# A change to a kernel

A Trainium2 kernel in raw Bass. Each change is traced through the code before it is run; then its result is given, and at the end why.

## The inputs

From the reference program:

~~~python
kernel_name = 'mk_seq_postln_d1_jaxref_r8_af30f6'
~~~

The reference program's inputs, by name, type and shape:

~~~text
L0_attn_x: float32 [2, 512, 256]
L0_attn_W_qkvz: float32 [256, 12288]
L0_attn_W_ba: float32 [256, 64]
L0_attn_conv_w: float32 [8192, 4]
L0_attn_dt_bias: float32 [32]
L0_attn_A_log: float32 [32]
L0_attn_norm_w: float32 [128]
L0_attn_W_out: float32 [4096, 256]
L0_ffn_Wr: float32 [256, 12]
L0_ffn_br: float32 [12]
L0_ffn_w1: float32 [12, 256, 640]
L0_ffn_b1: float32 [12, 640]
L0_ffn_w2: float32 [12, 640, 256]
L0_ffn_b2: float32 [12, 256]
L0_ffn_Wp1: float32 [256, 128]
L0_ffn_bp1: float32 [128]
L0_ffn_Wp2: float32 [128, 1]
L0_ffn_bp2: float32 [1]
~~~

## The kernel

This version passes the check below. Parts that the changes do not touch are left out, as marked.

~~~python
from contextlib import ExitStack
import concourse.bass as bass
from concourse import mybir
from concourse.alu_op_type import AluOpType as ALU
F32 = mybir.dt.float32
F16 = mybir.dt.float16
BF16 = mybir.dt.bfloat16
ACT = mybir.ActivationFunctionType
AX = mybir.AxisListType.X
P = 128
B, S, H = 2, 512, 256
NK, NV, D = 16, 32, 128
R = NV // NK
HT = H // P
M = B * S // P
CH = S // P
U = M * R
TAPS = 4
EPS = 1e-6
LN_EPS = 1e-5
LEVELS = 6
GATES = 6
BETA, NEG_GAMMA, GAMMA, KAPPA, TOTAL, LOGG = range(GATES)
E, TOPK, I = 12, 3, 640
IT = I // P
HP = H // 2
PARTS = [(0, 0), (0, 1), (1, 0)]
SCALE = 64.0
AHEAD = {"project": 2, "z": 1, "inverse": 1, "recur": 0}
def steps(stage, *items):
    return [(stage,) + item for item in items]
def convolve(t):
    return steps("project", ("proj", t), *(("tap", (t, j)) for j in range(1, TAPS)), ("silu", t))
def refine(half):
    return steps("inverse", *((s, g) for s in ("r0", "x1", "r1", "x2", "zT") for g in half))
def chain(stage, names, items):
    return steps(stage, *((name, x) for x in items for name in names))
GATE = chain("inverse", ["gate"], range(4))
INVERSE = chain("inverse", ["start"], range(2)) + [
    x for l in range(LEVELS) for s in ("y", "p", "turn") for x in chain("inverse", [s], [(l, 0), (l, 1)])]
RECUR = chain("recur", ["ks", "solve", "su"], range(CH))[1:]
WINDOWS = [
# ... lines 43 to 51 left out
    (steps("recur", ("power", 0)), 0.558, 0.575),
    (chain("inverse", ["aL"], range(4)), 0.204, 0.259),
    (convolve(0)[:1], 0.124, 0.156),
    (convolve(0)[1:], 0.232, 0.36),
    (convolve(1)[:1], 0.452, 0.484),
    (convolve(1)[1:], 0.484, 0.63),
    (refine((0, 1))[:4], 0.572, 0.646),
    (refine((0, 1))[4:], 0.646, 0.746),
    (refine((2, 3))[:4], 0.711, 0.783),
    (refine((2, 3))[4:], 0.784, 0.891),
    (chain("recur", ["weigh"], range(4)), 0.544, 0.744),
    (chain("recur", ["high"], range(4)), 0.582, 0.802),
    (chain("recur", ["tail"], range(4)), 0.624, 0.86),
    (chain("recur", ["output"], range(4)), 0.637, 0.963),
    (chain("z", ["z"], range(4)), 0.65, 0.885),
    (steps("project", ("tok", 0)), 0.556, 0.574),
# ... lines 68 to 77 left out
    (steps("recur", ("load", "out"), ("split", "out")), 0.135, 0.468),
# ... lines 79 to 83 left out
ORDER = ordered()
RINGS = {"fa": (0, 1), "fd": (2, 3, 4), "ba": (5, 6), "bd": (7,)}
def uses(ring, step, x):
# ... lines 87 to 96 left out
    if step == "start":
        return [("x0", x)] if ring == "fa" else []
    if step in ("y", "p"):
        return [(step,) + x] if ring == "fd" else []
    if step == "turn":
        return [("turn",) + x] if ring == "fa" else []
    if step in ("x1", "r1", "x2"):
        return [(step, x)] if ring == "fd" else []
    if step in ("r0", "zT"):
        return [(step, x)] if ring == "fa" else []
    if step in ("z", "solve"):
        return [(step, x)] if ring == "ba" else []
    if step == "ks":
        return [("ks", x)] if ring == "bd" else []
    if step == "su":
# ... lines 112 to 117 left out
def of_iteration(ring, n):
    return [(stage, use) for stage, step, x in ORDER if 0 <= n + AHEAD[stage] < NK for use in uses(ring, step, x)]
LISTS = {(ring, n): of_iteration(ring, n) for ring in RINGS for n in range(-2, NK)}
STARTS = {(ring, n): sum(len(LISTS[ring, i]) for i in range(-2, n)) for ring in RINGS for n in range(-2, NK)}
STAGE = {use: stage for ring in RINGS for stage, use in LISTS[ring, 1]}
def ordinal(ring, n, use):
    ahead = AHEAD[STAGE[use]]
    if isinstance(n, int):
        return STARTS[ring, n - ahead], LISTS[ring, n - ahead].index((STAGE[use], use))
    full = len(LISTS[ring, 1])
    return n * full + (STARTS[ring, 1] - (ahead + 1) * full), LISTS[ring, 1].index((STAGE[use], use))
def attention(nc, ins, y_tok, const, ones, bank):
    with ExitStack() as ctx:
        def sb(name, shape, dtype=F32):
            return ctx.enter_context(nc.sbuf_tensor(name, shape, dtype))
        def sem(name):
            return ctx.enter_context(nc.semaphore(name))
# ... lines 135 to 148 left out
        half = sb("half", [P, U])
        q_tok = sb("q_tok", [P, M, P])
        k_tok = sb("k_tok", [P, 2, M, P])
        v_tok = sb("v_tok", [P, 2, M, R, P])
        kT = sb("kT", [P, 2, M, P])
        qT = sb("qT", [P, M, P])
        work = sb("work", [P, 2, 4, P])
        qg, gl = work[:, 0], work[:, 1]
        IX = work
        qgT = sb("qgT", [P, 2, U, P])
        decay = sb("decay", [P, 2, 2, R, P])
        kkm = sb("kkm", [P, 2, 2, P])
        pT = sb("pT", [P, 2, U, P])
        aT = sb("aT", [P, U, P])
        aH = sb("aH", [P, U, P], F16)
        aL = sb("aL", [P, U, P], F16)
        ident16 = sb("ident16", [P, P], F16)
        minus16 = sb("minus16", [P, P], F16)
        X0 = sb("X0", [P, U, P], F16)
        Z0 = sb("Z0", [P, U, P], F16)
        Y = sb("Y", [P, 2, U // 2, P // 2], F16)
        res0 = Y[:].rearrange("p h u k -> p h (u k)").rearrange("p h (j d) -> p h j d", j=4)
        res1 = Y[:].bitcast(BF16).rearrange("p h u k -> p h (u k)").rearrange("p h (j d) -> p h j d", j=4)
        X1 = sb("X1", [P, 2, 4, P])
        Z = sb("Z", [P, U, P])
        zs = sb("zs", [P, U, P])
        kd = sb("kd", [P, 2, B, R, P])
        rh = sb("rh", [P, B, R, P])
        dl = sb("dl", [P, B, R, P])
        St = sb("St", [P, B, R, P])
# ... lines 179 to 190 left out
        ident, strict, upper, lower, first = (const[:, i] for i in range(5))
# ... lines 192 to 198 left out
        made, gate_step = sem("made"), sem("gate_step")
        fa_full, fa_evac, fd_full, fd_evac = map(sem, ("fa_full", "fa_evac", "fd_full", "fd_evac"))
        ba_full, ba_evac, bd_full, bd_evac = map(sem, ("ba_full", "ba_evac", "bd_full", "bd_evac"))
        gc_ready, tap_done, silu_done, sq_done = map(sem, ("gc_ready", "tap_done", "silu_done", "sq_done"))
        rs_ready, qg_ready, gl_ready, p_ready, z0_ready = map(sem, (
            "rs_ready", "qg_ready", "gl_ready", "p_ready", "z0_ready"))
        aL_ready, kd_ready, sq_out, sum_done, rso_ready, gated, kq_masked, aH_ready, ix_ready = map(sem, (
            "aL_ready", "kd_ready", "sq_out", "sum_done", "rso_ready", "gated", "kq_masked",
            "aH_ready", "ix_ready"))
        def fa(n, *use):
            before, k = ordinal("fa", n, use)
            return before + k
        def fd(n, *use):
            before, k = ordinal("fd", n, use)
            return before + k
        def ba(n, *use):
            before, k = ordinal("ba", n, use)
            return before + k
        def bd(n, *use):
            before, k = ordinal("bd", n, use)
            return before + k
        def place(ring, n, use):
            return bank[:, RINGS[ring][ordinal(ring, n, use)[1] % len(RINGS[ring])]]
        def fa_bank(n, *use):
            return place("fa", n, use)
        def fd_bank(n, *use):
            return place("fd", n, use)
        def ba_bank(n, *use):
            return place("ba", n, use)
        def bd_bank(n, *use):
            return place("bd", n, use)
        def half16(x):
            return x.bitcast(F16).rearrange("p (u t) -> p u t", u=8)
        def quads(x):
            return x.rearrange("p (a c) -> p a c", a=4)
        def run(eng, todo):
            def walk(n, par, known):
                for stage, step, arg in ORDER:
                    k = AHEAD[stage]
                    if (stage, step) in todo and (not known or 0 <= n + k < NK):
                        todo[stage, step](n + k, (par + k) % 2, arg)
            for n in (-2, -1, 0):
                walk(n, n % 2, True)
            with eng.Fori(0, (NK - 4) // 2) as i:
                walk(i * 2 + 1, 1, False)
                walk(i * 2 + 2, 0, False)
            for n in (NK - 3, NK - 2, NK - 1):
                walk(n, n % 2, True)
        with nc.Block() as block:
# ... lines 248 to 284 left out
            def _(pe):
# ... lines 286 to 293 left out
                def take_fa(n, *use):
                    return take("fa", fa_evac, n, use)
                def take_fd(n, *use):
                    return take("fd", fd_evac, n, use)
                def take_ba(n, *use):
                    return take("ba", ba_evac, n, use)
                def take_bd(n, *use):
                    return take("bd", bd_evac, n, use)
# ... lines 302 to 346 left out
                def turn_kq(n, par, _):
                    for name, rows, t in (("kT", k_tok[:, par], 1), ("qT", q_tok, 0)):
                        for h in range(2):
                            pe.wait_ge(fd_evac, fd(n, "tok", t, h) + 1)
                            out = take_fa(n, name, h)
                            for j in range(4):
                                last = turn(out[:, j * P:(j + 1) * P], rows[:, 4 * h + j], ident)
                            last.then_inc(fa_full, 1)
                def gate(n, par, g):
                    out = take_fa(n, "decay", g)
                    pe.wait_ge(gl_ready, 4 * n + g + 1)
                    for j in range(4):
                        last = mm(out[:, j * P:(j + 1) * P], gl[:, j], upper, start=True, stop=True)
                    last.then_inc(fa_full, 1)
                    out = take_fa(n, "qg", g)
                    pe.wait_ge(qg_ready, 4 * n + g + 1)
                    for j in range(4):
                        last = turn(out[:, j * P:(j + 1) * P], qg[:, j], ident)
                    last.then_inc(fa_full, 1)
                    out = take_fd(n, "kk", g)
                    pe.wait_ge(fa_evac, fa(n, "qT", g // 2) + 1)
                    for j in range(2):
                        m = 2 * g + j
                        mm(out[:, j * 2 * P:j * 2 * P + P], kT[:, par, m], kT[:, par, m], start=True, stop=True)
                        last = mm(out[:, j * 2 * P + P:(j + 1) * 2 * P], kT[:, par, m], qT[:, m],
                                  start=True, stop=True)
                    last.then_inc(fd_full, 1)
# ... lines 374 to 392 left out
                def p_level(n, par, lh):
                    l, h = lh
                    out = take_fd(n, "p", l, h)
                    pe.wait_ge(fd_evac, fd(n, "y", l, h) + 1)
                    if l:
                        pe.wait_ge(fa_evac, fa(n, "turn", l - 1, h) + 1)
                    for j in range(8):
                        last = mm(out[:, j * 64:(j + 1) * 64], Z0[:, 8 * h + j], Y[:, h, j], start=True, stop=True)
                    last.then_inc(fd_full, 1)
                def turn_level(n, par, lh):
                    l, h = lh
                    out = half16(take_fa(n, "turn", l, h))
                    pe.wait_ge(fd_evac, fd(n, "p", l, h) + 1)
                    for j in range(8):
                        last = turn(out[:, j], X0[:, 8 * h + j], ident16[:])
                    last.then_inc(fa_full, 1)
                def r0(n, par, g):
                    out = take_fa(n, "r0", g)
                    pe.wait_ge(aL_ready, 4 * n + g + 1)
                    for j in range(4):
                        u, at = 4 * g + j, slice(j * P, (j + 1) * P)
                        mm(out[:, at], aH[:, u], X0[:, u], start=True, stop=False)
                        mm(out[:, at], aL[:, u], X0[:, u], start=False, stop=False)
                        mm(out[:, at], ident16[:], X0[:, u], start=False, stop=False)
                        last = mm(out[:, at], minus16[:], ident16[:], start=False, stop=True)
                    last.then_inc(fa_full, 1)
                def step_x(n, g, name, res):
                    out = take_fd(n, name, g)
                    if name == "x1":
                        pe.wait_ge(fa_evac, fa(n, "r0", g) + 1)
                    else:
                        pe.wait_ge(fd_evac, fd(n, "r1", g) + 1)
                    for j in range(4):
                        last = mm(out[:, j * P:(j + 1) * P], Z0[:, 4 * g + j], res[:, g % 2, j], start=True, stop=True)
                    last.then_inc(fd_full, 1)
                def x1(n, par, g):
                    step_x(n, g, "x1", res0)
                def r1(n, par, g):
                    out = take_fd(n, "r1", g)
                    pe.wait_ge(fd_evac, fd(n, "x1", g) + 1)
                    for j in range(4):
                        last = mm(out[:, j * P:(j + 1) * P], aT[:, 4 * g + j], X1[:, g % 2, j], start=True, stop=True)
                    last.then_inc(fd_full, 1)
                def x2(n, par, g):
                    step_x(n, g, "x2", res1)
                def turn_z(n, par, g):
                    out = take_fa(n, "zT", g)
                    pe.wait_ge(fd_evac, fd(n, "x2", g) + 1)
                    for j in range(4):
                        last = turn(out[:, j * P:(j + 1) * P], X1[:, g % 2, j], ident)
                    last.then_inc(fa_full, 1)
                def z(n, par, i):
                    if i == 0:
                        pe.wait_ge(z_low, n + 1)
                    out = take_ba(n, "z", i)
                    for j in range(2):
                        m = 2 * i + j
                        for a in range(HT):
                            for k, (x, w) in enumerate(PARTS):
                                last = mm(out[:, j * 256:(j + 1) * 256], x16[:, x, a, m * P:(m + 1) * P], z16[:, w, a, :],
                                          start=(a == k == 0), stop=(a == HT - 1 and k == len(PARTS) - 1))
                    last.then_inc(ba_full, 1)
                def seqs(c):
                    return [(b, r, (b * CH + c) * R + r, slice((b * R + r) * P, (b * R + r + 1) * P))
                            for b in range(B) for r in range(R)]
                def ks(n, par, c):
                    out = take_bd(n, "ks", c)
                    for b in range(B):
                        last = mm(out[:, b * 2 * P:(b + 1) * 2 * P], kT[:, par, b * CH + c],
                                  St[:, b].rearrange("p r d -> p (r d)"), start=True, stop=True)
                    last.then_inc(bd_full, 1)
                    out = take_ba(n, "out", c)
                    for b, r, u, at in seqs(c):
                        mm(out[:, at], qgT[:, par, u], St[:, b, r], start=(b == r == 0), stop=False,
                           skip_group_check=True)
                def solve(n, par, c):
                    out = take_ba(n, "solve", c)
                    if c:
                        pe.wait_ge(bd_evac, bd(n, "ks", c) + 1)
                    else:
                        pe.wait_ge(fa_evac, fa(n, "zT", 3) + 1)
                    for b, r, u, at in seqs(c):
                        last = mm(out[:, at], Z[:, u], rh[:, b, r] if c else v_tok[:, par, b * CH + c, r],
                                  start=True, stop=True)
                    last.then_inc(ba_full, 1)
                def su(n, par, c):
                    if c < CH - 1:
                        out = take_bd(n, "su", c)
                        pe.wait_ge(kd_ready, (CH - 1) * n + c + 1)
                    pe.wait_ge(ba_evac, ba(n, "solve", c) + 1)
                    if c < CH - 1:
                        for b, r, u, at in seqs(c):
# ... lines 485 to 491 left out
                def tail(n, par, g):
# ... lines 493 to 497 left out
                    last.then_inc(ba_full, 1)
                def output(n, par, g):
                    if g == 0:
                        pe.wait_ge(out_low, n + 1)
# ... lines 502 to 506 left out
                                last = mm(out[:, j * H:(j + 1) * H], oT[:, g % 2, o, 2 * j + r], out16[:, w, r, :],
                                          start=(r == i == 0), stop=(r == R - 1 and i == len(PARTS) - 1))
                    last.then_inc(bd_full, 1)
                run(pe, {("project", "proj"): proj, ("project", "tok"): tok, ("project", "v"): turn_v,
                         ("project", "kq"): turn_kq, ("inverse", "gate"): gate, ("inverse", "start"): start,
                         ("inverse", "y"): y_level, ("inverse", "p"): p_level, ("inverse", "turn"): turn_level,
                         ("inverse", "r0"): r0, ("inverse", "x1"): x1, ("inverse", "r1"): r1,
                         ("inverse", "x2"): x2, ("inverse", "zT"): turn_z, ("z", "z"): z,
                         ("recur", "ks"): ks, ("recur", "solve"): solve, ("recur", "su"): su,
                         ("recur", "tail"): tail, ("recur", "output"): output})
            @block.scalar
            def _(act):
                do = nc.scalar.activation
                ba_v = con[:, 0, 0:512].rearrange("p (m n k) -> p m n k", m=M, n=NK)
                gsc = con[:, 1].rearrange("p (i m n r) -> p i m n r", i=4, m=M, n=NK)
                act.wait_ge(x_in, 48)
                do(x16[:, 0], xT, ACT.Copy).then_inc(x16_high, 1)
                act.wait_ge(x16_low, 2)
                act.wait_ge(made, 2)
                act.wait_ge(gate_step, 2)
                do(gsc[:, 0], ba_v[:, :, :, 0:R], ACT.Exp, scale=-1.0).then_inc(gate_step, 1)
                act.wait_ge(gate_step, 5)
                do(gsc[:, 2], gsc[:, 2], ACT.Exp, scale=-1.0).then_inc(gate_step, 1)
                act.wait_ge(gate_step, 6)
                do(gsc[:, 2], gsc[:, 2], ACT.Ln, bias=1.0).then_inc(gate_step, 1)
# ... lines 532 to 556 left out
                def split(n, par, which):
# ... lines 558 to 567 left out
                    else:
                        act.wait_ge(wo_in, 16 * n + 16)
                        if not isinstance(n, int) or n:
                            act.wait_ge(bd_full, bd(n - 1, "op", 3) + 1)
                        do(out16[:, 0], w_out, ACT.Copy, scale=normw[:, 0:1]).then_inc(out_high, 1)
                def silu(n, par, t):
                    act.wait_ge(tap_done, 12 * n + 3 * t + 3)
# ... lines 575 to 578 left out
                            .then_inc(sq_done, 1)
                def evac_v(n, par, rh):
                    r, h = rh
                    act.wait_ge(fa_full, fa(n, "v", r, h) + 1)
                    do(v_tok[:, par, 4 * h:4 * h + 4, r], quads(fa_bank(n, "v", r, h)), ACT.Copy).then_inc(fa_evac, 1)
                def turn_kq(n, par, _):
                    if not isinstance(n, int) or n:
                        act.wait_ge(fd_evac, fd(n - 1, "r1", 3) + 1)
                    for name, dst in (("kT", kT[:, par]), ("qT", qT)):
                        for h in range(2):
                            act.wait_ge(fa_full, fa(n, name, h) + 1)
                            do(dst[:, 4 * h:4 * h + 4], quads(fa_bank(n, name, h)), ACT.Copy).then_inc(fa_evac, 1)
                    act.wait_ge(gc_ready, n + 1)
                    act.wait_ge(fd_evac, fd(n, "tok", 0, 1) + 1)
                    decayed_queries(n, par, 0)
                def decayed_queries(n, par, g):
# ... lines 595 to 598 left out
                def gate(n, par, g):
                    act.wait_ge(fa_full, fa(n, "decay", g) + 1)
                    if not isinstance(n, int) or n or g >= 2:
                        act.wait_ge(p_ready, 4 * n + g - 1)
                    do(decay[:, g % 2].rearrange("p m r t -> p (m r t)"), fa_bank(n, "decay", g), ACT.Exp)\
                        .then_inc(fa_evac, 1)
                    act.wait_ge(fa_full, fa(n, "qg", g) + 1)
                    do(qgT[:, par, 4 * g:4 * g + 4], quads(fa_bank(n, "qg", g)), ACT.Copy).then_inc(fa_evac, 1)
                    if g < 3:
                        decayed_queries(n, par, g + 1)
                    if g:
                        high_part(n, g - 1)
                def high_part(n, g):
                    act.wait_ge(fd_evac, fd(n, "kk", g) + 1)
                    do(aH[:, 4 * g:4 * g + 4], aT[:, 4 * g:4 * g + 4], ACT.Copy).then_inc(aH_ready, 1)
                def start(n, par, h):
                    act.wait_ge(fa_full, fa(n, "x0", h) + 1)
                    do(X0[:, 8 * h:8 * h + 8], half16(fa_bank(n, "x0", h)), ACT.Copy).then_inc(fa_evac, 1)
                    if h == 0:
                        high_part(n, 3)
                def turn_level(n, par, lh):
                    l, h = lh
                    b = 2 ** (l + 1)
                    act.wait_ge(fa_full, fa(n, "turn", l, h) + 1)
                    src = fa_bank(n, "turn", l, h).bitcast(F16).rearrange("p (q w b) -> p q w b", w=2, b=b)[:, :, 1]
                    dst = Z0[:, 8 * h:8 * h + 8].rearrange("p u t -> p (u t)")\
                        .rearrange("p (q w b) -> p q w b", w=2, b=b)[:, :, 1]
                    do(dst, src, ACT.Copy).then_inc(fa_evac, 1)
                def r0(n, par, g):
                    act.wait_ge(fa_full, fa(n, "r0", g) + 1)
                    do(res0[:, g % 2], quads(fa_bank(n, "r0", g)), ACT.Copy, scale=-1.0).then_inc(fa_evac, 1)
                def turn_z(n, par, g):
                    act.wait_ge(fa_full, fa(n, "zT", g) + 1)
                    if not isinstance(n, int) or n:
                        act.wait_ge(ba_full, ba(n - 1, "solve", CH - 1) + 1)
                    do(Z[:, 4 * g:4 * g + 4], quads(fa_bank(n, "zT", g)), ACT.Copy).then_inc(fa_evac, 1)
                def z(n, par, i):
                    act.wait_ge(ba_full, ba(n, "z", i) + 1)
                    if not isinstance(n, int) or n:
                        act.wait_ge(ba_full, ba(n - 1, "oT", i) + 1)
                    do(zs[:, 4 * i:4 * i + 4], quads(ba_bank(n, "z", i)), ACT.Silu, scale=1.0 / SCALE).then_inc(ba_evac, 1)
                def solve(n, par, c):
                    act.wait_ge(ba_full, ba(n, "solve", c) + 1)
                    for b in range(B):
                        for r in range(R):
# ... lines 644 to 646 left out
                    last.then_inc(ba_evac, 1)
                def su(n, par, c):
                    act.wait_ge(ba_full, ba(n, "out", c) + 1)
                    src = ba_bank(n, "out", c).rearrange("p (b r d) -> p b r d", b=B, r=R)
                    if not isinstance(n, int) or n or c >= 2:
                        act.wait_ge(sum_done, 5 * n + c - 1)
                    do(sqo[:, c % 2], src, ACT.Square).then_inc(sq_out, 1)
                    dst = oo[:].rearrange("p (b c r) d -> p b c r d", b=B, c=CH)[:, :, c]
                    do(dst, src, ACT.Copy).then_inc(ba_evac, 1)
                def weigh(n, par, g):
                    act.wait_ge(gated, 4 * n + g + 1)
                    do(oo16[:, g, 0], oo[:, 4 * g:4 * g + 4], ACT.Copy).then_inc(oo_high, 1)
                def tail(n, par, g):
                    act.wait_ge(ba_full, ba(n, "oT", g) + 1)
                    do(oT[:, g % 2].rearrange("p k u d -> p (k u) d"), half16(ba_bank(n, "oT", g)), ACT.Copy)\
                        .then_inc(ba_evac, 1)
                run(act, {("project", "proj"): proj, ("project", "silu"): silu, ("project", "v"): evac_v,
                          ("project", "kq"): turn_kq, ("inverse", "gate"): gate, ("inverse", "start"): start,
                          ("inverse", "turn"): turn_level, ("inverse", "r0"): r0, ("inverse", "zT"): turn_z, ("z", "z"): z,
                          ("recur", "solve"): solve, ("recur", "su"): su, ("recur", "high"): weigh, ("recur", "tail"): tail,
                          ("project", "split"): split, ("z", "split"): split, ("recur", "split"): split})
            @block.vector
            def _(dve):
                tt, ts, stt = nc.vector.tensor_tensor, nc.vector.tensor_scalar, nc.vector.scalar_tensor_tensor
                nc.vector.memset(ones[:], 1.0).then_inc(made, 1)
# ... lines 672 to 675 left out
                dve.wait_ge(x16_high, 1)
                tt(x16[:, 1], xT, x16[:, 0], ALU.subtract).then_inc(x16_low, 1)
                dve.wait_ge(gate_in, 48)
                ts(normw[:], normw[:], SCALE, None, ALU.mult).then_inc(x16_low, 1)
# ... lines 680 to 751 left out
                def gate(n, par, g):
                    dve.wait_ge(fd_full, fd(n, "kk", g) + 1)
                    dve.wait_ge(fa_evac, fa(n, "decay", g) + 1)
                    kk = fd_bank(n, "kk", g).rearrange("p (m k t) -> p m k t", m=2, k=2)
                    if not isinstance(n, int) or n or g:
                        dve.wait_ge(p_ready, 4 * n + g)
                    tt(kkm[:], kk, const[:, 1:3].unsqueeze(1).broadcast_to([P, 2, 2, P]), ALU.mult)\
                        .then_inc(kq_masked, 1)
                    dve.wait_ge(kq_masked, 4 * n + g + 1)
                    for j in range(4):
                        u = 4 * g + j
                        last = stt(out=aT[:, u], in0=kkm[:, j // 2, 0], scalar=gc[:, par, BETA, u // 2, u % 2:u % 2 + 1],
                                   in1=decay[:, g % 2, j // 2, j % 2], op0=ALU.mult, op1=ALU.mult)
                    last.then_inc(fd_evac, 1)
                    Zg = Z0[:, 4 * g:4 * g + 4]
                    dve.wait_ge(fd_evac, fd(n, "kk", g) + 1)
                    tt(Zg, aT[:, 4 * g:4 * g + 4], first.unsqueeze(1).broadcast_to([P, 4, P]), ALU.mult)\
                        .then_inc(z0_ready, 1)
                    dve.wait_ge(z0_ready, 8 * n + 2 * g + 1)
                    tt(Zg, Zg, ident16[:].unsqueeze(1).broadcast_to([P, 4, P]), ALU.add).then_inc(z0_ready, 1)
                def y_level(n, par, lh):
                    l, h = lh
                    dve.wait_ge(fd_full, fd(n, "y", l, h) + 1)
                    tt(Y[:, h], fd_bank(n, "y", l, h).rearrange("p (u k) -> p u k", u=8),
                       ymask[:, l].unsqueeze(1).broadcast_to([P, 8, P // 2]), ALU.mult).then_inc(fd_evac, 1)
                def p_level(n, par, lh):
                    l, h = lh
                    b = 2 ** (l + 1)
                    dve.wait_ge(fd_full, fd(n, "p", l, h) + 1)
                    x = X0[:, 8 * h:8 * h + 8].rearrange("p u t -> p (u t)")\
                        .rearrange("p (q w b) -> p q w b", w=2, b=b)[:, :, 0]
                    tt(x, x, fd_bank(n, "p", l, h).rearrange("p (q b) -> p q b", b=b), ALU.subtract)\
                        .then_inc(fd_evac, 1)
                def x1(n, par, g):
                    dve.wait_ge(fd_full, fd(n, "x1", g) + 1)
                    if not isinstance(n, int) or n or g >= 2:
                        dve.wait_ge(fa_full, fa(n, "zT", g - 2) + 1 if g >= 2 else fa(n - 1, "zT", g + 2) + 1)
                    tt(X1[:, g % 2], X0[:, 4 * g:4 * g + 4], quads(fd_bank(n, "x1", g)), ALU.add).then_inc(fd_evac, 1)
                def r1(n, par, g):
                    dve.wait_ge(fd_full, fd(n, "r1", g) + 1)
                    dve.wait_ge(ix_ready, 4 * n + g + 1)
                    tt(res1[:, g % 2], IX[:, g % 2], quads(fd_bank(n, "r1", g)), ALU.subtract).then_inc(fd_evac, 1)
                def x2(n, par, g):
                    dve.wait_ge(fd_full, fd(n, "x2", g) + 1)
                    tt(X1[:, g % 2], X1[:, g % 2], quads(fd_bank(n, "x2", g)), ALU.add).then_inc(fd_evac, 1)
                def ks(n, par, c):
                    dve.wait_ge(bd_full, bd(n, "ks", c) + 1)
                    for b in range(B):
                        for r in range(R):
                            m = b * CH + c
                            at = slice((b * R + r) * P, (b * R + r + 1) * P)
                            last = stt(out=rh[:, b, r], in0=bd_bank(n, "ks", c)[:, at],
                                       scalar=gc[:, par, NEG_GAMMA, m, r:r + 1], in1=v_tok[:, par, m, r],
                                       op0=ALU.mult, op1=ALU.add)
                    last.then_inc(bd_evac, 1)
                def su(n, par, c):
                    if c < CH - 1:
                        dve.wait_ge(bd_full, bd(n, "su", c) + 1)
                        if c == 0:
                            nc.vector.tensor_copy(St[:].rearrange("p b r d -> p (b r d)"), bd_bank(n, "su", c))\
# ... lines 812 to 831 left out
                def weigh(n, par, g):
                    if g == 0:
                        dve.wait_ge(rso_ready, n + 2)
                        dve.wait_ge(ba_evac, ba(n, "out", CH - 1) + 1)
                    for j in range(4):
                        u = 4 * g + j
                        last = stt(out=oo[:, u], in0=oo[:, u], scalar=rso[:, u:u + 1], in1=zs[:, u],
                                   op0=ALU.mult, op1=ALU.mult)
                    last.then_inc(gated, 1)
                def output(n, par, g):
                    dve.wait_ge(bd_full, bd(n, "op", g) + 1)
                    dst = acc[:, 2 * g:2 * g + 2].rearrange("p m h -> p (m h)")
                    stt(out=dst, in0=bd_bank(n, "op", g), scalar=1.0 / SCALE, in1=dst, op0=ALU.mult, op1=ALU.add)\
                        .then_inc(bd_evac, 1)
                run(dve, {("project", "split"): split, ("z", "split"): split, ("recur", "split"): split,
                          ("project", "tap"): tap, ("project", "tok"): tok, ("inverse", "gate"): gate,
                          ("inverse", "y"): y_level, ("inverse", "p"): p_level,
                          ("inverse", "x1"): x1, ("inverse", "r1"): r1, ("inverse", "x2"): x2,
                          ("recur", "ks"): ks, ("recur", "su"): su, ("recur", "weigh"): weigh, ("recur", "output"): output})
            @block.gpsimd
            def _(pool):
                tt = nc.gpsimd.tensor_tensor
                nc.gpsimd.memset(half[:], -0.5).then_inc(rso_ready, 1)
                pool.wait_ge(rso_ready, 1)
                pool.wait_ge(gate_in, 48)
                pool.wait_ge(const_in, 32)
                def tok(n, par, t):
                    pool.wait_ge(fd_evac, fd(n, "norm", t) + 1)
                    tt(rs[:, t], ss[:, t], half[:, 0:M], ALU.pow).then_inc(rs_ready, 1)
                def decay_operand(n, par, g):
                    if not isinstance(n, int) or n or g:
                        pool.wait_ge(fa_full, fa(n, "decay", g - 1) + 1 if g else fa(n - 1, "decay", 3) + 1)
                    tt(gl.rearrange("p (m r) d -> p m r d", m=2),
                       lower.unsqueeze(1).unsqueeze(1).broadcast_to([P, 2, R, P]),
                       gc[:, par, LOGG, 2 * g:2 * g + 2].unsqueeze(3).broadcast_to([P, 2, R, P]), ALU.mult)\
                        .then_inc(gl_ready, 1)
                def turn_kq(n, par, _):
                    pool.wait_ge(gc_ready, n + 1)
                    if not isinstance(n, int) or n:
                        pool.wait_ge(fd_evac, fd(n - 1, "r1", 3) + 1)
                    decay_operand(n, par, 0)
                def gate(n, par, g):
                    if g < 3:
                        decay_operand(n, par, g + 1)
                    pool.wait_ge(fa_evac, fa(n, "decay", g) + 1)
                    pool.wait_ge(kq_masked, 4 * n + g + 1)
                    tt(pT[:, par, 4 * g:4 * g + 4].rearrange("p (m r) d -> p m r d", m=2),
                       kkm[:, :, 1].unsqueeze(2).broadcast_to([P, 2, R, P]), decay[:, g % 2], ALU.mult).then_inc(p_ready, 1)
                def low_part(n, par, g):
                    pool.wait_ge(aH_ready, 4 * n + g + 1)
                    tt(aL[:, 4 * g:4 * g + 4], aT[:, 4 * g:4 * g + 4], aH[:, 4 * g:4 * g + 4], ALU.subtract)\
                        .then_inc(aL_ready, 1)
                def x1(n, par, g):
                    pool.wait_ge(fd_evac, fd(n, "x1", g) + 1)
                    tt(IX[:, g % 2], ident.unsqueeze(1).broadcast_to([P, 4, P]), X1[:, g % 2], ALU.subtract)\
                        .then_inc(ix_ready, 1)
                def decayed_keys(n, par, c):
                    if c < CH - 1:
                        if not isinstance(n, int) or n or c >= 2:
                            pool.wait_ge(bd_full, bd(n, "su", c - 2) + 1 if c >= 2 else bd(n - 1, "su", 2 - c) + 1)
                        tt(kd[:, c % 2],
                           k_tok[:, par].rearrange("p (b c) d -> p b c d", b=B)[:, :, c].unsqueeze(2)
                           .broadcast_to([P, B, R, P]),
                           gc[:, par, KAPPA].rearrange("p (b c) r -> p b c r", b=B)[:, :, c].unsqueeze(3)
                           .broadcast_to([P, B, R, P]), ALU.mult).then_inc(kd_ready, 1)
                def z(n, par, i):
                    if i == 3:
                        pool.wait_ge(gc_ready, n + 1)
                        decayed_keys(n, par, 0)
                        decayed_keys(n, par, 1)
                def solve(n, par, c):
                    if c == 2:
                        decayed_keys(n, par, 2)
                def low_outputs(n, par, g):
                    pool.wait_ge(oo_high, 4 * n + g + 1)
                    tt(oo16[:, g, 1], oo[:, 4 * g:4 * g + 4], oo16[:, g, 0], ALU.subtract).then_inc(oo_low, 1)
                def power(n, par, _):
                    pool.wait_ge(sum_done, 5 * n + 5)
                    tt(rso[:], sso[:], half[:], ALU.pow).then_inc(rso_ready, 1)
                run(pool, {("project", "tok"): tok, ("project", "kq"): turn_kq, ("inverse", "gate"): gate,
                           ("inverse", "aL"): low_part, ("inverse", "x1"): x1, ("z", "z"): z, ("recur", "solve"): solve,
                           ("recur", "power"): power, ("recur", "high"): low_outputs})
H32 = 5
FFN_H = [(t, h) for t in range(IT) for h in range(2)]
FFN_O = list(range(M // 2))
def feed_forward(nc, ins, y, const, ones, bank, out_dram):
    with ExitStack() as ctx:
        def sb(name, shape, dtype=F32):
            return ctx.enter_context(nc.sbuf_tensor(name, shape, dtype))
        def sem(name):
            return ctx.enter_context(nc.semaphore(name))
# ... lines 923 to 947 left out
        before = sb("before", [P, E, E])
        rank = sb("rank", [P, M, E])
        weigh = sb("weigh", [P, 2, M, E])
# ... lines 951 to 960 left out
        ident = const[:, 0]
# ... lines 962 to 969 left out
        HK, OK = len(FFN_H), len(FFN_O)
        def h_bank(k):
            return bank[:, k % 2]
        def o_bank(k):
            return bank[:, 2 + k % 2]
# ... lines 975 to 987 left out
        def pow_chunks(pool, base):
            pool.wait_ge(norm_step, base + M + 2)
            nc.gpsimd.tensor_tensor(rstd[:], rstd[:], power[:], ALU.pow).then_inc(norm_step, 1)
# ... lines 991 to 1183 left out
                def split1(n, par):
                    split(n, w1_high, w1_low, w1_16, w1, par)
                def split2(n, par):
                    split(n, w2_high, w2_low, w2_16, w2, par)
                split1(0, 0)
                split1(1, 1)
                def per_expert(x):
                    return x.unsqueeze(2).broadcast_to([P, M, E])
# ... lines 1192 to 1286 left out
            def _(pool):
                nc.gpsimd.memset(power[:], -0.5).then_inc(power_made, 1)
                pool.wait_ge(power_made, 1)
                pow_chunks(pool, 0)
                tt = nc.gpsimd.tensor_tensor
                for g in range(4):
                    pool.wait_ge(y16_high, g + 1)
                    at = slice(2 * g * P, (2 * g + 2) * P)
                    tt(y16[:, 1, :, at], yT[:, :, at], y16[:, 0, :, at], ALU.subtract).then_inc(y16_low, 1)
                def first(n, par):
                    for k, (t, h) in enumerate(FFN_H):
                        pool.wait_ge(h_evac, n * HK + k + 1)
                        at = slice(h * S, (h + 1) * S)
                        tt(h16[:, par, 1, t, at], h32[:, k % H32], h16[:, par, 0, t, at], ALU.subtract)\
                            .then_inc(h_low, 1)
                with pool.Fori(0, E // 2) as i:
                    first(i * 2, 0)
                    first(i * 2 + 1, 1)
                pow_chunks(pool, M + 3)
def program(nc, ins, out):
    with ExitStack() as ctx:
        y = ctx.enter_context(nc.sbuf_tensor("y", [P, M, H], F32))
        const = ctx.enter_context(nc.sbuf_tensor("const_sb", [P, 5, P], F32))
        ones = ctx.enter_context(nc.sbuf_tensor("ones", [P, P], F32))
        bank = ctx.enter_context(nc.psum_tensor("bank", [P, 8, 512], F32))
        attention(nc, ins, y, const, ones, bank)
        feed_forward(nc, ins, y, const, ones, bank, out)
# ... lines 1314 to 1324 left out
def kernel(**inputs):
# ... lines 1326 to 1328 left out
    def attn(name):
        return np.ascontiguousarray(inputs["L0_attn_" + name])
    def ffn(name):
        return np.ascontiguousarray(inputs["L0_ffn_" + name])
# ... lines 1333 to 1346 left out
    ins = {k: nc.dram_tensor("in_" + k, a.shape, F32, kind="ExternalInput").ap() for k, a in arrays.items()}
    out = nc.dram_tensor("out_dram", (B, S, H), F32, kind="ExternalOutput").ap()
# ... lines 1349 to 1352 left out
~~~

## The check

Each version is built for the chip and then run in the instruction-level simulator with its race detector on. The run must end, and the outputs must be finite and agree with the reference within bounds. A version can fail by a data race, a semaphore race, a deadlock, NaN or inf, wrong values, a read of memory that it has not written, or a refusal by the build. The simulator fills memory that was never written with NaN and refuses most reads of bytes that still belong to an earlier tile.

## Change 1, to the kernel above

~~~diff
--- before.py
+++ after.py
@@ -32,7 +32,7 @@
 def convolve(t):
     return steps("project", ("proj", t), *(("tap", (t, j)) for j in range(1, TAPS)), ("silu", t))
 def refine(half):
-    return steps("inverse", *((s, g) for s in ("r0", "x1", "r1", "x2", "zT") for g in half))
+    return steps("inverse", *((s, g) for s in ("res", "once", "Z") for g in half))
 def chain(stage, names, items):
     return steps(stage, *((name, x) for x in items for name in names))
 GATE = chain("inverse", ["gate"], range(4))
@@ -55,10 +55,10 @@
     (convolve(0)[1:], 0.232, 0.36),
     (convolve(1)[:1], 0.452, 0.484),
     (convolve(1)[1:], 0.484, 0.63),
-    (refine((0, 1))[:4], 0.572, 0.646),
-    (refine((0, 1))[4:], 0.646, 0.746),
-    (refine((2, 3))[:4], 0.711, 0.783),
-    (refine((2, 3))[4:], 0.784, 0.891),
+    (refine((0, 1))[:2], 0.572, 0.646),
+    (refine((0, 1))[2:], 0.646, 0.746),
+    (refine((2, 3))[:2], 0.711, 0.783),
+    (refine((2, 3))[2:], 0.784, 0.891),
     (chain("recur", ["weigh"], range(4)), 0.544, 0.744),
     (chain("recur", ["high"], range(4)), 0.582, 0.802),
     (chain("recur", ["tail"], range(4)), 0.624, 0.86),
@@ -100,9 +100,9 @@
         return [(step,) + x] if ring == "fd" else []
     if step == "turn":
         return [("turn",) + x] if ring == "fa" else []
-    if step in ("x1", "r1", "x2"):
+    if step == "res":
         return [(step, x)] if ring == "fd" else []
-    if step in ("r0", "zT"):
+    if step in ("once", "Z"):
         return [(step, x)] if ring == "fa" else []
     if step in ("z", "solve"):
         return [(step, x)] if ring == "ba" else []
@@ -154,7 +154,6 @@
         qT = sb("qT", [P, M, P])
         work = sb("work", [P, 2, 4, P])
         qg, gl = work[:, 0], work[:, 1]
-        IX = work
         qgT = sb("qgT", [P, 2, U, P])
         decay = sb("decay", [P, 2, 2, R, P])
         kkm = sb("kkm", [P, 2, 2, P])
@@ -169,7 +168,7 @@
         Y = sb("Y", [P, 2, U // 2, P // 2], F16)
         res0 = Y[:].rearrange("p h u k -> p h (u k)").rearrange("p h (j d) -> p h j d", j=4)
         res1 = Y[:].bitcast(BF16).rearrange("p h u k -> p h (u k)").rearrange("p h (j d) -> p h j d", j=4)
-        X1 = sb("X1", [P, 2, 4, P])
+        once = sb("once", [P, 2, 4, P], F16)
         Z = sb("Z", [P, U, P])
         zs = sb("zs", [P, U, P])
         kd = sb("kd", [P, 2, B, R, P])
@@ -202,9 +201,9 @@
         gc_ready, tap_done, silu_done, sq_done = map(sem, ("gc_ready", "tap_done", "silu_done", "sq_done"))
         rs_ready, qg_ready, gl_ready, p_ready, z0_ready = map(sem, (
             "rs_ready", "qg_ready", "gl_ready", "p_ready", "z0_ready"))
-        aL_ready, kd_ready, sq_out, sum_done, rso_ready, gated, kq_masked, aH_ready, ix_ready = map(sem, (
+        aL_ready, kd_ready, sq_out, sum_done, rso_ready, gated, kq_masked, aH_ready, res_high = map(sem, (
             "aL_ready", "kd_ready", "sq_out", "sum_done", "rso_ready", "gated", "kq_masked",
-            "aH_ready", "ix_ready"))
+            "aH_ready", "res_high"))
         def fa(n, *use):
             before, k = ordinal("fa", n, use)
             return before + k
@@ -406,40 +405,33 @@
                     for j in range(8):
                         last = turn(out[:, j], X0[:, 8 * h + j], ident16[:])
                     last.then_inc(fa_full, 1)
-                def r0(n, par, g):
-                    out = take_fa(n, "r0", g)
+                def residual(n, par, g):
+                    out = take_fd(n, "res", g)
                     pe.wait_ge(aL_ready, 4 * n + g + 1)
+                    pe.wait_ge(fa_evac, fa(n, "turn", LEVELS - 1, g // 2) + 1)
                     for j in range(4):
                         u, at = 4 * g + j, slice(j * P, (j + 1) * P)
                         mm(out[:, at], aH[:, u], X0[:, u], start=True, stop=False)
                         mm(out[:, at], aL[:, u], X0[:, u], start=False, stop=False)
                         mm(out[:, at], ident16[:], X0[:, u], start=False, stop=False)
                         last = mm(out[:, at], minus16[:], ident16[:], start=False, stop=True)
+                    last.then_inc(fd_full, 1)
+                def apply_once(n, par, g):
+                    out = take_fa(n, "once", g)
+                    pe.wait_ge(res_high, 4 * n + g + 1)
+                    for j in range(4):
+                        last = mm(out[:, j * P:(j + 1) * P], res0[:, g % 2, j], Z0[:, 4 * g + j], start=True, stop=True)
                     last.then_inc(fa_full, 1)
-                def step_x(n, g, name, res):
-                    out = take_fd(n, name, g)
-                    if name == "x1":
-                        pe.wait_ge(fa_evac, fa(n, "r0", g) + 1)
-                    else:
-                        pe.wait_ge(fd_evac, fd(n, "r1", g) + 1)
+                def finish_z(n, par, g):
+                    out = take_fa(n, "Z", g)
+                    pe.wait_ge(fd_evac, fd(n, "res", g) + 1)
+                    pe.wait_ge(fa_evac, fa(n, "once", g) + 1)
                     for j in range(4):
-                        last = mm(out[:, j * P:(j + 1) * P], Z0[:, 4 * g + j], res[:, g % 2, j], start=True, stop=True)
-                    last.then_inc(fd_full, 1)
-                def x1(n, par, g):
-                    step_x(n, g, "x1", res0)
-                def r1(n, par, g):
-                    out = take_fd(n, "r1", g)
-                    pe.wait_ge(fd_evac, fd(n, "x1", g) + 1)
-                    for j in range(4):
-                        last = mm(out[:, j * P:(j + 1) * P], aT[:, 4 * g + j], X1[:, g % 2, j], start=True, stop=True)
-                    last.then_inc(fd_full, 1)
-                def x2(n, par, g):
-                    step_x(n, g, "x2", res1)
-                def turn_z(n, par, g):
-                    out = take_fa(n, "zT", g)
-                    pe.wait_ge(fd_evac, fd(n, "x2", g) + 1)
-                    for j in range(4):
-                        last = turn(out[:, j * P:(j + 1) * P], X1[:, g % 2, j], ident)
+                        u, at = 4 * g + j, slice(j * P, (j + 1) * P)
+                        mm(out[:, at], res0[:, g % 2, j], once[:, g % 2, j], start=True, stop=False)
+                        mm(out[:, at], res1[:, g % 2, j], Z0[:, u], start=False, stop=False)
+                        mm(out[:, at], res0[:, g % 2, j], Z0[:, u], start=False, stop=False)
+                        last = mm(out[:, at], ident16[:], Z0[:, u], start=False, stop=True)
                     last.then_inc(fa_full, 1)
                 def z(n, par, i):
                     if i == 0:
@@ -470,7 +462,7 @@
                     if c:
                         pe.wait_ge(bd_evac, bd(n, "ks", c) + 1)
                     else:
-                        pe.wait_ge(fa_evac, fa(n, "zT", 3) + 1)
+                        pe.wait_ge(fa_evac, fa(n, "Z", 3) + 1)
                     for b, r, u, at in seqs(c):
                         last = mm(out[:, at], Z[:, u], rh[:, b, r] if c else v_tok[:, par, b * CH + c, r],
                                   start=True, stop=True)
@@ -510,8 +502,8 @@
                 run(pe, {("project", "proj"): proj, ("project", "tok"): tok, ("project", "v"): turn_v,
                          ("project", "kq"): turn_kq, ("inverse", "gate"): gate, ("inverse", "start"): start,
                          ("inverse", "y"): y_level, ("inverse", "p"): p_level, ("inverse", "turn"): turn_level,
-                         ("inverse", "r0"): r0, ("inverse", "x1"): x1, ("inverse", "r1"): r1,
-                         ("inverse", "x2"): x2, ("inverse", "zT"): turn_z, ("z", "z"): z,
+                         ("inverse", "res"): residual, ("inverse", "once"): apply_once, ("inverse", "Z"): finish_z,
+                         ("z", "z"): z,
                          ("recur", "ks"): ks, ("recur", "solve"): solve, ("recur", "su"): su,
                          ("recur", "tail"): tail, ("recur", "output"): output})
             @block.scalar
@@ -582,8 +574,6 @@
                     act.wait_ge(fa_full, fa(n, "v", r, h) + 1)
                     do(v_tok[:, par, 4 * h:4 * h + 4, r], quads(fa_bank(n, "v", r, h)), ACT.Copy).then_inc(fa_evac, 1)
                 def turn_kq(n, par, _):
-                    if not isinstance(n, int) or n:
-                        act.wait_ge(fd_evac, fd(n - 1, "r1", 3) + 1)
                     for name, dst in (("kT", kT[:, par]), ("qT", qT)):
                         for h in range(2):
                             act.wait_ge(fa_full, fa(n, name, h) + 1)
@@ -624,14 +614,21 @@
                     dst = Z0[:, 8 * h:8 * h + 8].rearrange("p u t -> p (u t)")\
                         .rearrange("p (q w b) -> p q w b", w=2, b=b)[:, :, 1]
                     do(dst, src, ACT.Copy).then_inc(fa_evac, 1)
-                def r0(n, par, g):
-                    act.wait_ge(fa_full, fa(n, "r0", g) + 1)
-                    do(res0[:, g % 2], quads(fa_bank(n, "r0", g)), ACT.Copy, scale=-1.0).then_inc(fa_evac, 1)
-                def turn_z(n, par, g):
-                    act.wait_ge(fa_full, fa(n, "zT", g) + 1)
+                def residual(n, par, g):
+                    act.wait_ge(fd_full, fd(n, "res", g) + 1)
+                    if g >= 2:
+                        act.wait_ge(fa_full, fa(n, "Z", g - 2) + 1)
+                    do(res0[:, g % 2], quads(fd_bank(n, "res", g)), ACT.Copy, scale=-1.0).then_inc(res_high, 1)
+                def apply_once(n, par, g):
+                    act.wait_ge(fa_full, fa(n, "once", g) + 1)
+                    if g >= 2:
+                        act.wait_ge(fa_full, fa(n, "Z", g - 2) + 1)
+                    do(once[:, g % 2], quads(fa_bank(n, "once", g)), ACT.Copy).then_inc(fa_evac, 1)
+                def finish_z(n, par, g):
+                    act.wait_ge(fa_full, fa(n, "Z", g) + 1)
                     if not isinstance(n, int) or n:
                         act.wait_ge(ba_full, ba(n - 1, "solve", CH - 1) + 1)
-                    do(Z[:, 4 * g:4 * g + 4], quads(fa_bank(n, "zT", g)), ACT.Copy).then_inc(fa_evac, 1)
+                    do(Z[:, 4 * g:4 * g + 4], quads(fa_bank(n, "Z", g)), ACT.Copy).then_inc(fa_evac, 1)
                 def z(n, par, i):
                     act.wait_ge(ba_full, ba(n, "z", i) + 1)
                     if not isinstance(n, int) or n:
@@ -662,7 +659,8 @@
                         .then_inc(ba_evac, 1)
                 run(act, {("project", "proj"): proj, ("project", "silu"): silu, ("project", "v"): evac_v,
                           ("project", "kq"): turn_kq, ("inverse", "gate"): gate, ("inverse", "start"): start,
-                          ("inverse", "turn"): turn_level, ("inverse", "r0"): r0, ("inverse", "zT"): turn_z, ("z", "z"): z,
+                          ("inverse", "turn"): turn_level, ("inverse", "res"): residual, ("inverse", "once"): apply_once,
+                          ("inverse", "Z"): finish_z, ("z", "z"): z,
                           ("recur", "solve"): solve, ("recur", "su"): su, ("recur", "high"): weigh, ("recur", "tail"): tail,
                           ("project", "split"): split, ("z", "split"): split, ("recur", "split"): split})
             @block.vector
@@ -782,18 +780,12 @@
                         .rearrange("p (q w b) -> p q w b", w=2, b=b)[:, :, 0]
                     tt(x, x, fd_bank(n, "p", l, h).rearrange("p (q b) -> p q b", b=b), ALU.subtract)\
                         .then_inc(fd_evac, 1)
-                def x1(n, par, g):
-                    dve.wait_ge(fd_full, fd(n, "x1", g) + 1)
-                    if not isinstance(n, int) or n or g >= 2:
-                        dve.wait_ge(fa_full, fa(n, "zT", g - 2) + 1 if g >= 2 else fa(n - 1, "zT", g + 2) + 1)
-                    tt(X1[:, g % 2], X0[:, 4 * g:4 * g + 4], quads(fd_bank(n, "x1", g)), ALU.add).then_inc(fd_evac, 1)
-                def r1(n, par, g):
-                    dve.wait_ge(fd_full, fd(n, "r1", g) + 1)
-                    dve.wait_ge(ix_ready, 4 * n + g + 1)
-                    tt(res1[:, g % 2], IX[:, g % 2], quads(fd_bank(n, "r1", g)), ALU.subtract).then_inc(fd_evac, 1)
-                def x2(n, par, g):
-                    dve.wait_ge(fd_full, fd(n, "x2", g) + 1)
-                    tt(X1[:, g % 2], X1[:, g % 2], quads(fd_bank(n, "x2", g)), ALU.add).then_inc(fd_evac, 1)
+                def residual(n, par, g):
+                    dve.wait_ge(res_high, 4 * n + g + 1)
+                    if g >= 2:
+                        dve.wait_ge(fa_full, fa(n, "Z", g - 2) + 1)
+                    stt(out=res1[:, g % 2], in0=quads(fd_bank(n, "res", g)), scalar=-1.0, in1=res0[:, g % 2],
+                        op0=ALU.mult, op1=ALU.subtract).then_inc(fd_evac, 1)
                 def ks(n, par, c):
                     dve.wait_ge(bd_full, bd(n, "ks", c) + 1)
                     for b in range(B):
@@ -846,8 +838,7 @@
                 run(dve, {("project", "split"): split, ("z", "split"): split, ("recur", "split"): split,
                           ("project", "tap"): tap, ("project", "tok"): tok, ("inverse", "gate"): gate,
                           ("inverse", "y"): y_level, ("inverse", "p"): p_level,
-                          ("inverse", "x1"): x1, ("inverse", "r1"): r1, ("inverse", "x2"): x2,
-                          ("recur", "ks"): ks, ("recur", "su"): su, ("recur", "weigh"): weigh, ("recur", "output"): output})
+                          ("inverse", "res"): residual, ("recur", "ks"): ks, ("recur", "su"): su, ("recur", "weigh"): weigh, ("recur", "output"): output})
             @block.gpsimd
             def _(pool):
                 tt = nc.gpsimd.tensor_tensor
@@ -867,8 +858,6 @@
                         .then_inc(gl_ready, 1)
                 def turn_kq(n, par, _):
                     pool.wait_ge(gc_ready, n + 1)
-                    if not isinstance(n, int) or n:
-                        pool.wait_ge(fd_evac, fd(n - 1, "r1", 3) + 1)
                     decay_operand(n, par, 0)
                 def gate(n, par, g):
                     if g < 3:
@@ -881,10 +870,6 @@
                     pool.wait_ge(aH_ready, 4 * n + g + 1)
                     tt(aL[:, 4 * g:4 * g + 4], aT[:, 4 * g:4 * g + 4], aH[:, 4 * g:4 * g + 4], ALU.subtract)\
                         .then_inc(aL_ready, 1)
-                def x1(n, par, g):
-                    pool.wait_ge(fd_evac, fd(n, "x1", g) + 1)
-                    tt(IX[:, g % 2], ident.unsqueeze(1).broadcast_to([P, 4, P]), X1[:, g % 2], ALU.subtract)\
-                        .then_inc(ix_ready, 1)
                 def decayed_keys(n, par, c):
                     if c < CH - 1:
                         if not isinstance(n, int) or n or c >= 2:
@@ -909,7 +894,7 @@
                     pool.wait_ge(sum_done, 5 * n + 5)
                     tt(rso[:], sso[:], half[:], ALU.pow).then_inc(rso_ready, 1)
                 run(pool, {("project", "tok"): tok, ("project", "kq"): turn_kq, ("inverse", "gate"): gate,
-                           ("inverse", "aL"): low_part, ("inverse", "x1"): x1, ("z", "z"): z, ("recur", "solve"): solve,
+                           ("inverse", "aL"): low_part, ("z", "z"): z, ("recur", "solve"): solve,
                            ("recur", "power"): power, ("recur", "high"): low_outputs})
 H32 = 5
 FFN_H = [(t, h) for t in range(IT) for h in range(2)]
~~~

### Trace

1. The diff, hunk by hunk.
- `refine`: stages r0, x1, r1, x2, zT become res, once, Z; the windows split at 2 instead of 4.
- `uses`: "res" on ring fd (banks 2, 3, 4); "once" and "Z" on ring fa (banks 0, 1).
- `IX = work` is removed; `work` still holds `qg` and `gl`.
- `X1` (F32, 2x4x128) becomes `once` (F16, 2x4x128). `res0` and `res1` appear only as context lines.
- Semaphore `ix_ready` becomes `res_high`.
- PE: `residual`, `apply_once`, `finish_z`; `solve` waits on "Z".
- ACT: `turn_kq` loses a wait on r1; new `residual`, `apply_once`, `finish_z`.
- DVE: x1, r1, x2 are replaced by `residual`.
- Pool: `turn_kq` loses its r1 wait and `x1` goes.
- The dispatch tables follow.

2. Rings. Per pass, PE issues res 0, res 1, then once 0, once 1, Z 0, Z 1, then the same for groups 2 and 3. ACT evacuates both "once" and "Z" with `then_inc(fa_evac, 1)`, and DVE evacuates "res" with `then_inc(fd_evac, 1)`. Each use has one evacuation, so ring counts agree with `LISTS`. `ordered` and `take` are left out. Nothing printed leaves a use without its increment.

3. Is there a deadlock? For group 2, ACT `residual` waits `fa_full` for "Z" 0, which PE issued before res 2. For group 0 no such wait exists. `finish_z` waits `fd_evac` of res and `fa_evac` of once, both produced by steps earlier in the order. `res_high` counts 4 per n: group 0 of n = 0 needs 1, group 3 needs 4, group 0 of n = 1 needs 5, and group 3 of n = 15 needs 64; one ACT increment each. No cycle appears.

4. Operands. `res0[:, g % 2, j]` is F16 [128,128] stationary, `Z0` F16 moving; `res1` BF16 stationary with `Z0` F16. The old `step_x` already multiplied an F16 `Z0` with a BF16 `res1`, so the pairing with roles swapped is two 16-bit types. Output is 4 slices of 128 fp32, 512 columns, one 2 KiB bank, each group of four matmuls finished before the next opens. The DVE `stt` takes one PSUM input and one SBUF input, within the Trainium skill's PSUM page limit of one PSUM tensor input for VectorE. Legal.

5. The res bank has two readers: ACT in `residual`, then DVE after `res_high`. Could they collide in one bank? DVE first executes `dve.wait_ge(res_high, 4 * n + g + 1)`, and that increment is attached to the ACT read, so it fires on completion. They are ordered. The next write of the bank follows DVE's `fd_evac`, hence follows both.

6. Where do `res0` and `res1` live? The unchanged lines are `res0 = Y[:].rearrange(...)` and `res1 = Y[:].bitcast(BF16).rearrange(...)`. `Y` is [128, 2, 8, 64] F16: per partition 2 halves of 512 elements, 1024 bytes each. `res0[:, 0]` is 4x128 F16, bytes 0 to 1023; `res1[:, 0]` is 4x128 BF16, bytes 0 to 1023. Index 1 of each covers bytes 1024 to 2047. The two names are the same bytes. In the old flow, `res1` overwrote `res0` only after x1 had consumed it.

7. Are the two now live together? Take n = 0, g = 0.
- ACT writes `res0[:, 0]`, then increments `res_high` to 1.
- PE `apply_once`: `pe.wait_ge(res_high, 4 * n + g + 1)`, i.e. 1, then reads `res0[:, g % 2, j]` for j = 0..3.
- DVE `residual`: `dve.wait_ge(res_high, 4 * n + g + 1)`, i.e. 1, then `stt(out=res1[:, g % 2], ...)`, writing the same 1024 bytes.

Is there an edge from PE's read to DVE's write? DVE's only other wait is `if g >= 2:` on `fa_full` of "Z" g - 2, which precedes neither of these for g = 0; for g = 2 it is "Z" 0, also earlier than once 2. Is there an edge from the write to the read? `apply_once` waits on `res_high` and, through `take_fa`, on `fa_evac`, which ACT increments. For g = 0 the preceding fa use is the turn of the levels or another ACT evacuation; none of these follows DVE's `residual`. So both engines are released by the same increment and touch the same bytes unordered. For g = 1, PE issues once 1 after once 0 and waits only for `res_high` 2, while DVE's write needs only `res_high` 2 too.

8. Does an indirect order rescue a later trip? In a middle trip, n = 7, g = 2: `res_high` reaches 4·7+3 = 31, then PE reads `res0[:, 0]` and DVE writes `res1[:, 0]`, whose extra wait is on "Z" 0. PE's take for once 2 needs evacuation of an earlier fa use, done by ACT. Those wait for "Z" results of groups 0 and 1, not for res 2. The last trip, n = 15, g = 3, has the same form with `res_high` 64. The engines run independently and synchronise only through semaphores, as the Trainium skill's architecture page states, so the access pair remains unordered on every iteration.

9. The same alias in `finish_z`. It waits `fd_evac` of "res", so DVE has overwritten the bytes; it then reads `res0` as F16 where BF16 low parts now stand, for the `once` product and the `Z0` product. That is ordered, but the operand is a reinterpreted bit pattern. For example a low part near 1e-4 in BF16 is about 0x38D1, which as F16 is about 0.6. The values would be wrong and finite even without the race.

10. Remaining places. `once` for group 2 is written after `fa_full` of "Z" 0, its last reader. `res0` of group 2 likewise waits for "Z" 0. For the next n, ACT's `residual` waits `fd_full` of its own res, which PE issued after the earlier "Z"; PE matmuls complete in program order by the TensorE page of the Trainium skill. Closed.

11. The removed r1 waits guarded `work`, since IX shared bytes with `qg` and `gl`. IX has no reader or writer any more. `decay_operand` keeps its wait on `fa_full` of "decay"; `decayed_queries` is left out. `aT` is now read by `high_part` and `low_part`, and PE's residual waits `aL_ready` before the next pass's "kk" is issued, ahead of DVE's next write. `Z0` needs the last turn, which `pe.wait_ge(fa_evac, fa(n, "turn", LEVELS - 1, g // 2) + 1)` supplies.

12. Weighing. The first fault met is at n = 0 (the first inverse pass), group 0: PE's reads of `res0[:, 0]` in `apply_once` against DVE's write of `res1[:, 0]`, same bytes, released by the same `res_high` value. It holds on every schedule as a missing order, and the race detector is on. The destroyed `res0` in `finish_z` would come after as wrong values, a fault ranked second because it shows only at the output comparison. The forecast is a data race.

Verdict before the run: it fails with a data race (chance of passing: 3 in 100).

### Result

The version failed with a data race.

~~~text
RaceCondition: Single-core race (core 0)
READ(Y) without proper synchronization with prior op WRITE(Y) which is DVE instruction #102, but this READ is only synchronized with DVE instructions through #101.
Prior Instruction I-8995 : DVE TensorScalarPtr wait:S[res_high]>=1 out=[dt.bfloat16@Y_set:[[1024, 128], [1, 512]]] in=[dt.float32@bank_set+1536:[[4096, 128], [1, 512]], -1, dt.float16@Y_set:[[1024, 128], [1, 512]]] op0=AluOpType.mult reverse0=False op1=AluOpType.subtract reverse1=False apply_transpose=False is_tensor_scalar_addr=False is_scalar_tensor_tensor=True is_tensor_tensor_scan=False negate_second_output=False  update:S[fd_evac]++1
Current Instruction I-894 :  PE Matmult wait:S[res_high]>=1 out=[dt.float32@bank_set:[[4096, 128], [1, 128]]] in=[dt.float16@Z0_set:[[2048, 128], [1, 128]], dt.float16@Y_set:[[1024, 128], [1, 128]]] start_tensor_calc=True stop_tensor_calc=True tile_size=(128, 128) tile_position=(0, 0) 
~~~

## Trying a fix

Trace steps 6 and 7 found this fault; step 9 found its ordered sequel. I-8995 is the DVE write of `res1` in `Y_set`, I-894 the PE read of `res0`, both released by `res_high` at 1. Both parts must survive until `finish_z`, so `res1` needs separate bytes; another wait alone cannot suffice.

~~~diff
--- before.py
+++ after.py
@@ -168,5 +168,5 @@
         Y = sb("Y", [P, 2, U // 2, P // 2], F16)
         res0 = Y[:].rearrange("p h u k -> p h (u k)").rearrange("p h (j d) -> p h j d", j=4)
-        res1 = Y[:].bitcast(BF16).rearrange("p h u k -> p h (u k)").rearrange("p h (j d) -> p h j d", j=4)
+        res1 = sb("res1", [P, 2, 4, P], BF16)
         once = sb("once", [P, 2, 4, P], F16)
         Z = sb("Z", [P, U, P])
~~~

DVE then writes bytes that `apply_once` never reads, and `finish_z` finds both parts intact. Reuse of `res1` follows "Z" of group g - 2, or the next `res` in PE order. The 2048 bytes per partition for `res1` plus 2048 for `once` equal the 4096 of the removed `X1`. The remaining risks are the accuracy of the single residual and an order resting on left-out lines; both look small. Chance of passing: 90 in 100.

The patched version passed the check.

The run confirms that the patched version builds, ends and agrees with the reference in the simulator; it was not run on a chip. The patch cures the fault: `res1` has its own bytes and the writer keeps the same waits, so no order is added. It gives up the sharing with `Y`, at 2048 bytes per partition, and no part of the change. The pass also answers the doubt, raised with the patch, about the accuracy of the single residual, within the check's bounds.

## Why change 1 failed

The rule that decides the case is that engines order only through semaphores; it comes from the Trainium skill's architecture page.

Before the change the alias was safe. DVE wrote `res1` in `r1` after `fd_full` of "r1", which PE raised after x1 had read `res0`, and nothing read `res0` again.

A chip would be harmed: even with lucky timing, `finish_z` reads `res0` after DVE has replaced it (not run).

The trace in hindsight. The forecast before the run of the change was right. Steps 6 and 7 decided it: the shared 1024 bytes per index, and one `res_high` value releasing both engines.

Step 7 is too narrow for g = 1 where PE "waits only for `res_high` 2": `apply_once` first calls `take_fa(n, "once", g)`, which is handed `fa_evac` and likely waits on it. The race at g = 0 stands without it.

Step 2's issue order, step 3's "PE issued before res 2" and step 8's "unordered on every iteration" rest on `ordered` and `take`, which are left out; the failing run stopped at the first pair. The pass of the patched version settles the deadlock doubt for the simulator.

Step 9's second fault, `finish_z` reading an overwritten `res0`, is absent from the patched version, because the separate `res1` removes it together with the race.

To carry over. When a change lengthens the life of a buffer or adds a later reader, look up in the unchanged allocation lines whether another name shares its bytes, then check that each write through that other name is ordered, directly or through a chain of waits, after every read of the first value, not merely after the same producer.
